# A change to a kernel

A Trainium2 kernel in Tile for eight cores. Each change is traced through the code before it is run; then its result is given, and at the end why.

## The inputs

From the reference program:

~~~python
kernel_name = 'mk_flamingo_gated_d1_seqx_r4_d47246'
~~~

The reference program's inputs, by name, type and shape, before any split over the cores:

~~~text
x: bfloat16 [4, 1024, 256]
ctx_1024: bfloat16 [4, 64, 256]
g_xattn: bfloat16 [1]
g_ffn: bfloat16 [1]
L0_xattn_Wq: bfloat16 [256, 256]
L0_xattn_Wk: bfloat16 [256, 256]
L0_xattn_Wv: bfloat16 [256, 256]
L0_xattn_gru_wih: bfloat16 [768, 256]
L0_xattn_gru_whh: bfloat16 [768, 256]
L0_xattn_gru_bih: bfloat16 [768]
L0_xattn_gru_bhh: bfloat16 [768]
L0_xattn_slot_norm_w: bfloat16 [256]
L0_xattn_input_norm_w: bfloat16 [256]
L0_ffn_gate_w: bfloat16 [16, 256]
L0_ffn_up_w: bfloat16 [16, 1024, 256]
L0_ffn_up_b: bfloat16 [16, 1024]
L0_ffn_gw: bfloat16 [16, 1024, 256]
L0_ffn_gb: bfloat16 [16, 1024]
L0_ffn_down_w: bfloat16 [16, 256, 1024]
L0_ffn_down_b: bfloat16 [16, 256]
L0_ffn_sh_gate_w: bfloat16 [512, 256]
L0_ffn_sh_up_w: bfloat16 [512, 256]
L0_ffn_sh_down_w: bfloat16 [256, 512]
~~~

## The kernel

This version passes the check below. Parts that the changes do not touch are left out, as marked.

~~~python
import math
import concourse.bass as bass
import concourse.tile as tile
from concourse import mybir
from concourse.libnrt import PhysicalAddress, get_dma_mask_from_physical, logical_to_physical_core_id
BF = mybir.dt.bfloat16
F16 = mybir.dt.float16
F32 = mybir.dt.float32
U32 = mybir.dt.uint32
ALU = mybir.AluOpType
ACT = mybir.ActivationFunctionType
AX = mybir.AxisListType
ET = mybir.EngineType
RG = [list(range(8))]
CORES = ("core_a", "core_b", "hbm")
EDGES = (-16.02, -6.0, -3.0, -1.5, -0.5, 0.0, 0.4, 0.7, 0.9, 1.1, 1.3, 1.5, 1.8, 2.2, 3.0, 5.0, 9.0, 16.02)
ROUNDS = 5
CAP = 96
def input_shard_spec():
    return {
        "x": (None, CORES, None),
        "L0_ffn_up_w": (CORES, None, None),
        "L0_ffn_up_b": (CORES, None),
        "L0_ffn_gw": (CORES, None, None),
        "L0_ffn_gb": (CORES, None),
        "L0_ffn_down_w": (CORES, None, None),
        "L0_ffn_down_b": (CORES, None),
    }
def kernel(tc, ins, outs):
    nc = tc.nc
    hd = nc.dram_tensor("hd_rows", [4096, 256], F16)
    dd = [nc.dram_tensor(f"dd_rows{e}", [4096, 256], BF) for e in range(3)]
    with tc.sbuf_pool(name="cst", bufs=1) as P, tc.sbuf_pool(name="wk", bufs=2) as W, \
            tc.psum_pool(name="ps", bufs=1) as PS:
        with tc.manual_schedule(engines={ET.PE, ET.Activation, ET.DVE, ET.Pool, ET.SP}):
            body(tc, nc, ins, outs[0], hd, dd, P, W, PS)
def body(tc, nc, ins, out, hd, dd, P, W, PS):
    V, A, G, T, S = nc.vector, nc.scalar, nc.gpsimd, nc.tensor, nc.sync
    BUFS = {"r": 2, "z": 2, "hn": 2, "m": 1, "wt": 1}
    def ps(tag, shape, dt=F32):
        return PS.tile(shape, dt, tag=tag, name=f"ps_{tag}", bufs=BUFS[tag])
    def after(d, target, why):
        tc.add_manual_dep(d.ins, target.ins.name, mybir.DependencyInfo(
            mybir.DependencyClass.Sync, mybir.DependencyReason.DATA), reason=why)
    def rowsplit(ap):
        return ap.rearrange("(c p) f -> p c f", p=128)
    ctx_sb = P.tile([128, 2, 256], BF, name="ctx_sb")
    S.dma_start(out=ctx_sb[:], in_=ins["ctx_1024"][:, :, :].rearrange("(i j) m f -> (j m) i f", i=2))
    x_sb = P.tile([128, 4, 256], BF, name="x_sb")
    for i in range(2):
        S.dma_start(out=x_sb[:, 2 * i:2 * i + 2, :], in_=ins["x"][2 * i:2 * i + 2, :, :].rearrange("b p f -> p b f"))
    wk_sb = P.tile([128, 2, 256], BF, name="wk_sb")
    A.dma_start(out=wk_sb[:], in_=rowsplit(ins["L0_xattn_Wk"][:, :]))
    wq_sb = P.tile([128, 2, 256], BF, name="wq_sb")
    A.dma_start(out=wq_sb[:], in_=rowsplit(ins["L0_xattn_Wq"][:, :]))
    wih_sb = P.tile([128, 6, 256], BF, name="wih_sb")
    whh_sb = P.tile([128, 6, 256], BF, name="whh_sb")
    wv_sb = P.tile([128, 2, 256], BF, name="wv_sb")
    rows = P.tile([4, 128], BF, name="rows")
    rowsb = P.tile([12, 128], BF, name="rowsb")
# ... lines 61 to 67 left out
    bhn_row = P.tile([1, 256], BF, name="bhn_row")
    S.dma_start(out=bhn_row[:], in_=ins["L0_xattn_gru_bhh"][512:768].rearrange("(o f) -> o f", o=1))
    g_row = P.tile([1, 2], BF, name="g_row")
    S.dma_start(out=g_row[0:1, 0:1], in_=ins["g_xattn"][:].rearrange("(o f) -> o f", o=1))
    S.dma_start(out=g_row[0:1, 1:2], in_=ins["g_ffn"][:].rearrange("(o f) -> o f", o=1))
    gate_sb = P.tile([16, 256], BF, name="gate_sb")
    S.dma_start(out=gate_sb[:], in_=ins["L0_ffn_gate_w"][:, :])
    shg_sb = P.tile([128, 4, 256], BF, name="shg_sb")
    shu_sb = P.tile([128, 4, 256], BF, name="shu_sb")
    shd_sb = P.tile([128, 2, 512], BF, name="shd_sb")
    S.dma_start(out=shg_sb[:], in_=rowsplit(ins["L0_ffn_sh_gate_w"][:, :]))
    S.dma_start(out=shu_sb[:], in_=rowsplit(ins["L0_ffn_sh_up_w"][:, :]))
    rows2 = P.tile([32, 128], BF, name="rows2")
    db_row = P.tile([128, 2, 256], BF, name="db_row")
    raww = P.tile([128, 2, 2, 8, 256], BF, name="raww", tag="big0")
    upw, gww = raww[:, 0], raww[:, 1]
    dww = P.tile([128, 2, 2, 1024], BF, name="dww", tag="big2")
    wbf = P.tile([128, 512], BF, name="wbf")
    V.memset(wbf[:], 0.0)
    ones32 = P.tile([128, 128], F32, name="ones32")
    G.memset(ones32[:], 1.0)
    id32 = P.tile([128, 128], F32, name="id32")
    G.affine_select(out=id32[:], in_=ones32[:], compare_op=ALU.is_equal, fill=0.0, base=0,
                    pattern=[[-1, 128]], channel_multiplier=1)
    mhalf = P.tile([128, 8], F32, name="mhalf")
    G.memset(mhalf[:], -0.5)
    tiny = P.tile([128, 2], F32, name="tiny")
    V.memset(tiny[:], 0.0)
    A.activation(tiny[:, 0:1], tiny[:, 1:2], ACT.Tanh)
    onesc = P.tile([128, 1], F16, name="onesc")
    V.memset(onesc[:], 1.0)
    onesf = P.tile([128, 128], F16, name="onesf")
    G.memset(onesf[:], 1.0)
    onesbf = P.tile([128, 128], BF, name="onesbf")
    V.memset(onesbf[:], 1.0)
    idbf = P.tile([128, 128], BF, name="idbf")
    V.tensor_copy(idbf[:], id32[:])
    id16 = P.tile([128, 128], F16, name="id16")
    V.tensor_copy(id16[:], id32[:])
    idh16 = P.tile([128, 128], F16, name="idh16")
    V.tensor_scalar(idh16[:], id32[:], 0.5, None, op0=ALU.mult)
    ones1 = P.tile([1, 512], BF, name="ones1")
    V.memset(ones1[:], 1.0)
    def keep_warm(n, tag="wt"):
        p = ps(tag, [128, 512])
        for _ in range(n):
            T.matmul(p[:], lhsT=wbf[:, 0:128], rhs=wbf[:], start=True, stop=True)
    keep_warm(7)
    junk = P.tile([128, 256], BF, name="junk")
    cs = P.tile([128, 2], F32, name="cs")
    for i in range(2):
        V.scalar_tensor_tensor(junk[:], ctx_sb[:, i, :], 1.0, ctx_sb[:, i, :], op0=ALU.mult, op1=ALU.mult, accum_out=cs[:, i:i + 1])
    vc = P.tile([128, 2], F32, name="vc")
    V.tensor_scalar(vc[:], cs[:], 1.0 / 256, 1e-6, op0=ALU.mult, op1=ALU.add)
    cr = P.tile([128, 2], F32, name="cr")
    G.tensor_tensor(cr[:], vc[:], mhalf[:, 0:2], op=ALU.pow)
    st6 = P.tile([128, 4, 6], F32, name="st6")
    mv = P.tile([128, 4, 2], F32, name="mv")
# ... lines 126 to 129 left out
    vx5t = P.tile([128, 4], F32, name="vx5")
    vx5 = vx5t[:]
    V.tensor_scalar(vx5, mv[:, :, 1], 1e-5, None, op0=ALU.add)
    rstdt = P.tile([128, 4], F32, name="rstd")
    rstd = rstdt[:]
    G.tensor_tensor(rstd, vx5, mhalf[:, 0:4], op=ALU.pow)
    wihT = P.tile([128, 2, 768], BF, name="wihT")
    whhT = P.tile([128, 2, 768], BF, name="whhT")
    def gruT(src, c, tag):
        p = ps(tag, [128, 6, 128], BF)
        for q in range(6):
            T.transpose(p[:, q, :], src[:, q, 128 * c:128 * (c + 1)], idbf[:])
        return p[:].rearrange("p q f -> p (q f)")
    pn = P.tile([128, 2, 256], F16, name="pn")
    for i in range(2):
        A.activation(pn[:, i, :], ctx_sb[:, i, :], ACT.Identity, scale=cr[:, i:i + 1])
    gq = P.tile([128, 2, 256], F16, name="gq")
# ... lines 147 to 151 left out
    cols = P.tile([128, 16], F32, name="cols")
    wslot16 = P.tile([128, 2], F32, name="wslot16")
# ... lines 154 to 161 left out
    pnT = P.tile([128, 2, 256], F16, name="pnT")
    for c in range(2):
        A.activation(pnT[:, c, :], pp[c][:], ACT.Identity, scale=cols[:, 2 + c:3 + c])
    pwv = ps("wt", [128, 2, 256], BF)
# ... lines 166 to 168 left out
    wvT = P.tile([128, 2, 256], BF, name="wvT")
    A.copy(wvT[:].rearrange("p c f -> p (c f)"), pwv[:].rearrange("p c f -> p (c f)"))
    at = P.tile([128, 2, 256], F16, name="at")
# ... lines 172 to 176 left out
    s0 = P.tile([128, 4, 256], F16, name="s0")
    for b in range(4):
        V.tensor_scalar(s0[:, b, :], x_sb[:, b, :], mv[:, b, 0:1], rstd[:, b:b + 1], op0=ALU.subtract, op1=ALU.mult)
    ms0 = P.tile([128, 4], F32, name="ms0")
# ... lines 181 to 183 left out
    rs = W.tile([128, 4], F32, name="rs")
    G.tensor_tensor(rs[:], ms0[:], mhalf[:, 0:4], op=ALU.pow)
    sl0 = P.tile([128, 2, 512], F16, name="sl0")
# ... lines 187 to 194 left out
    VT = P.tile([128, 2, 256], F16, name="VT")
# ... lines 196 to 203 left out
    xT = P.tile([128, 2, 512], BF, name="xT")
    sl = sl0
    brz = P.tile([128, 4], F32, name="brz")
    tg = P.tile([128, 2], F32, name="tg")
    zh = P.tile([128, 2, 2], F16, name="zh")
    G.memset(zh[:], 0.0)
    eps4 = P.tile([1, 4], F32, name="eps4")
    G.memset(eps4[:], 1024e-6)
    ablk = P.tile([128, 2, 2, 128], F16, name="ablk")
    G.memset(ablk[:], 0.0)
    vp = P.tile([128, 2, 768], F16, name="vp")
    def zero_piece(k):
        e, i = k // 4, k % 4
        return S.dma_start(out=dd[e][1024 * i:1024 * (i + 1), :].rearrange("(p k a) f -> p k (a f)", p=128, k=4),
                           in_=wbf[:].unsqueeze(1).to_broadcast([128, 4, 512]))
    shgT = P.tile([128, 2, 512], BF, name="shgT")
    shuT = P.tile([128, 2, 512], BF, name="shuT")
    shdT = P.tile([128, 4, 256], BF, name="shdT")
    ugT = P.tile([128, 2, 2, 2, 1024], BF, name="ugT", tag="big3")
    upT, gwT = ugT[:, 0], ugT[:, 1]
    dwT = P.tile([128, 2, 8, 256], BF, name="dwT")
    def filler(name, tag, eng):
        p = ps(tag, [128, 8, 128], BF)
        flat = p[:].rearrange("p q f -> p (q f)")
        if name in ("shg", "shu"):
            src, dst = (shg_sb, shgT) if name == "shg" else (shu_sb, shuT)
            for c in range(2):
                for q in range(4):
                    T.transpose(p[:, 4 * c + q, :], src[:, q, 128 * c:128 * (c + 1)], idbf[:])
            d = dst[:].rearrange("p c f -> p (c f)")
        elif name == "xT":
            for c in range(2):
                for b in range(4):
                    T.transpose(p[:, 4 * c + b, :], x_sb[:, b, 128 * c:128 * (c + 1)], idbf[:])
            d = xT[:].rearrange("p c f -> p (c f)")
        elif name == "shd":
            for f in range(4):
                for q in range(2):
                    T.transpose(p[:, 2 * f + q, :], shd_sb[:, q, 128 * f:128 * (f + 1)], idbf[:])
            d = shdT[:].rearrange("p f d -> p (f d)")
        else:
            kind, e, k = name
            if kind == "d":
# ... lines 247 to 249 left out
                d = dwT[:, e, 4 * k:4 * k + 4, :].rearrange("p f d -> p (f d)")
            else:
                src, dst = (upw, upT) if kind == "u" else (gww, gwT)
                for q in range(8):
                    T.transpose(p[:, q, :], src[:, e, q, 128 * k:128 * (k + 1)], idbf[:])
                d = dst[:, e, k, :]
        return lambda: eng(d, flat)
    def values(i):
        for n0, n1 in ((0, 512), (512, 768)):
            p = ps("r" if n0 == 0 else "z", [128, 512])
            for j in range(2):
                T.matmul(p[:, 0:n1 - n0], lhsT=VT[:, j, 128 * i:128 * (i + 1)], rhs=wihT[:, j, n0:n1], start=j == 0, stop=j == 1)
            (V.tensor_copy if i == 0 else A.copy)(vp[:, i, n0:n1], p[:, 0:n1 - n0])
    gw18 = P.tile([128, 2, 18], BF, name="gw18")
    gsq = P.tile([128, 2, 16], BF, name="gsq")
    ax = P.tile([128, 4, 18], F32, name="ax")
    wsum = P.tile([128, 16], F32, name="wsum")
    nrm = P.tile([128, 16], F32, name="nrm")
    lsend = P.tile([128, 8, 10], F32, name="lsend")
    def gate_weights():
        pgt = ps("wt", [128, 2, 16], BF)
        for c in range(2):
            T.transpose(pgt[:, c, :], gate_sb[:, 128 * c:128 * (c + 1)], idbf[0:16, 0:16])
        G.memset(gw18[:, :, 16:18], 1.0 / 256)
        V.tensor_copy(gw18[:, :, 0:16], pgt[:])
        V.scalar_tensor_tensor(gsq[:], gw18[:, :, 0:16], 1.01, gw18[:, :, 0:16], op0=ALU.mult, op1=ALU.mult)
    nsq = P.tile([128, 18], F32, name="nsq")
# ... lines 277 to 290 left out
    def gate_norms():
        phalf = P.tile([128, 16], F32, name="phalf")
        G.memset(phalf[:], 0.5)
        G.tensor_tensor(nrm[:], nsq[:, 0:16], phalf[:], op=ALU.pow)
        G.tensor_copy(lsend[:, :, 8:10], nrm[:].rearrange("p (s e) -> p s e", e=2))
    def fill(name, tag="wt", eng=A.copy):
        return filler(name, tag, eng)
    sq = None
    rc = {}
    for it in range(3):
        pm = ps("m", [128, 512])
        psc = pm[:, 0:256].rearrange("p (b m) -> p b m", b=4)
        if it > 0:
# ... lines 304 to 307 left out
            ms = W.tile([128, 4], F32, name="ms")
            V.tensor_scalar(ms[:], pm[:, 256:260], 1.0 / 256, 1e-6, op0=ALU.mult, op1=ALU.add)
            rs = W.tile([128, 4], F32, name="rs")
# ... lines 311 to 314 left out
        def hid(tag, f0, c, bias):
            p = ps(tag, [128, 512])
            for j in range(2):
                T.matmul(p[:], lhsT=whhT[:, j, f0 + 128 * c:f0 + 128 * (c + 1)], rhs=sl[:, j, :], start=j == 0, stop=j == 1 and not bias)
            if bias:
                T.matmul(p[:], lhsT=bhn_row[0:1, 128 * c:128 * (c + 1)], rhs=ones1[:], start=False, stop=True)
            return p
        if it == 0:
            pwih.append(gruT(wih_sb, 1, "hn"))
            prb = ps("wt", [128, 12], BF)
            T.transpose(prb[:], rowsb[:], idbf[0:12, 0:12])
        else:
            if it == 1:
                gate_sums()
            else:
                routing_consts_a(rc, P, V, id32)
            gr = [hid("r", 0, 0, False)]
            if it == 1:
                keep_warm(2)
        sc = W.tile([128, 4, 64], F32, name="sc")
        pt = []
        for i in range(2):
            V.tensor_mul(sc[:, 2 * i:2 * i + 2], psc[:, 2 * i:2 * i + 2], rs[:, 2 * i:2 * i + 2].unsqueeze(2).to_broadcast([128, 2, 64]))
        if it == 0:
            V.tensor_copy(wihT[:, 1, :], pwih[1])
        for i in range(2):
            p = ps("m" if i == 0 else "z", [128, 128])
            T.transpose(p[:], sc[:, 2 * i:2 * i + 2, :].rearrange("p b m -> p (b m)"), id32[:])
            pt.append(p)
        st = W.tile([128, 4], F32, name="st")
        ex = W.tile([128, 2, 128], F16, name="ex")
        for i in range(2):
            V.tensor_reduce(st[:, i:i + 1], pt[i][:], axis=AX.X, op=ALU.max, negate=True)
        for i in range(2):
            A.activation(ex[:, i, :], pt[i][:], ACT.Exp, bias=st[:, i:i + 1], accum_out=st[:, 2 + i:3 + i])
        ev = W.tile([128, 8, 4], F32, name="ev")
# ... lines 351 to 354 left out
        stb = W.tile([128, 2], F32, name="stb")
        V.tensor_scalar(stb[:], st[:, 0:2], -10.0 * math.log(2.0), None, op0=ALU.add)
        if it == 0:
            pwhh = [gruT(whh_sb, c, "hn") for c in range(2)]
            A.copy(whhT[:, 0, :], pwhh[0])
            V.tensor_copy(whhT[:, 1, :], pwhh[1])
            V.tensor_copy(cols[:, 4:16], prb[:])
# ... lines 362 to 365 left out
            V.tensor_scalar(brz[:], brz[:], 0.5, None, op0=ALU.mult)
            gr = [hid("r", 0, c, False) for c in range(2)]
            gn, gz = [], []
        else:
            if it == 1:
                routing_consts_pool(rc, P, G, ones32)
                gate_norms()
            else:
                routing_consts_b(rc, P, V, id32)
            gr.append(hid("r", 0, 1, False))
            fill(("u", 0, 0) if it == 1 else ("d", 0, 1), "wt", V.tensor_copy)()
            gn = [hid("hn", 512, 0, True)]
        pu_ = ps("m", [128, 512])
        T.matmul(pu_[:, 0:4], lhsT=ones32[0:1, :], rhs=eps4[:], start=True, stop=False, skip_group_check=True)
        xe = W.tile([128, 2, 8], F32, name="xe")
        for i in range(2):
            cmb = A.activation(xe[:, i, :], ev[:, :, i], ACT.Exp, bias=stb[:, i:i + 1], scale=-1.0)
        zs = W.tile([128, 2, 8], F32, name="zs")
        zt = W.tile([128, 2], F32, name="zt")
# ... lines 385 to 389 left out
        for i in range(2):
            T.matmul(pu_[:, 2 * i:2 * i + 2], lhsT=ex[:, i, :], rhs=zh[:, i, :], start=False, stop=True, skip_group_check=True)
        ri = W.tile([128, 4], F16, name="ri")
        with nc.allow_low_precision(reason="fp16 normaliser feeds an fp16 matmul"):
            V.reciprocal(ri[:], pu_[:, 0:4])
        zi = W.tile([128, 2], F32, name="zi")
        V.reciprocal(zi[:], zt[:])
        rb = W.tile([128, 4, 64], F16, name="rb")
        V.tensor_copy(rb[:], ri[:].unsqueeze(2).to_broadcast([128, 4, 64]))
        e2 = W.tile([128, 2, 128], F16, name="e2")
        for i in range(2):
            V.tensor_scalar(e2[:, i, :], ex[:, i, :], zi[:, i:i + 1], None, op0=ALU.mult)
        gn.append(hid("hn", 512, 0 if it == 0 else 1, True))
        pR = pu_[:, 256:512].rearrange("p (i t) -> p i t", i=2)
        for i in range(2):
            T.matmul(pR[:, i, :], lhsT=rb[:, 2 * i:2 * i + 2, :].rearrange("p j m -> p (j m)"), rhs=id16[:], start=True, stop=True)
        if it == 0:
            gn.append(hid("hn", 512, 1, True))
        else:
            gz = [hid("z", 256, c, False) for c in range(2)]
        for j in range(2):
            V.tensor_mul(ablk[64 * j:64 * (j + 1), :, j, :], e2[64 * j:64 * (j + 1)], pR[64 * j:64 * (j + 1)])
        if it == 2:
            routing_consts_c(rc, P, V, id32)
        def gx(p, f0, first):
            for i in range(2):
                T.matmul(p[:, 256 * i:256 * (i + 1)], lhsT=vp[:, i, f0:f0 + 128], rhs=ablk[:, i].rearrange("p j t -> p (j t)"),
                         start=first and i == 0, stop=True, skip_group_check=True)
        loads = []
        if it == 0:
# ... lines 420 to 424 left out
            loads.append(S.dma_start(out=rows2[16:32, :], in_=ins["L0_ffn_gb"][:, :].rearrange("e (c p) -> (e c) p", p=128)))
            loads.append(S.dma_start(out=db_row[:], in_=ins["L0_ffn_down_b"][:, :].unsqueeze(0).to_broadcast([128, 2, 256])))
            loads.append(zero_piece(0))
        elif it == 1:
            loads.append(S.dma_start(out=upw[:, 1], in_=rowsplit(ins["L0_ffn_up_w"][1])))
            loads.append(S.dma_start(out=gww[:, 1], in_=rowsplit(ins["L0_ffn_gw"][1])))
            loads.append(S.dma_start(out=dww[:, 1], in_=rowsplit(ins["L0_ffn_down_w"][1])))
            for k in (1, 2):
                loads.append(zero_piece(k))
        else:
            for k in (3, 4, 5, 6, 7):
                loads.append(zero_piece(k))
        for d in loads:
            after(d, cmb, "keep the queues free for the statistics")
        def act(name, p, func, bias, scale):
            t = W.tile([128, 512], F16, name=name, bufs=1)
            A.activation(t[:], p[:], func, bias=bias, scale=scale)
            return t
        for c in range(2):
            gx(gr[c], 128 * c, False)
        if it == 0:
            gz = [hid("z", 256, c, False) for c in range(2)]
        for c in range(2):
            gx(gz[c], 256 + 128 * c, False)
        tr = [act(f"tr{c}", gr[c], ACT.Tanh, brz[:, c:c + 1], 0.5) for c in range(2)]
        px_, u = [], []
# ... lines 451 to 456 left out
        for c in range(2):
            t = W.tile([128, 512], F16, name=f"u{c}", bufs=1)
            V.scalar_tensor_tensor(t[:], tr[c][:], 1.0, gn[c][:], op0=ALU.add, op1=ALU.mult)
            T.matmul(px_[c][:], lhsT=idh16[:], rhs=t[:], start=False, stop=True, skip_group_check=True)
        evs = [fill(win[0], "wt"), fill(win[1], "hn"), fill(win[2], "hn")]
        n_, zq, wq_ = [], [], []
        for c in range(2):
            tz = act(f"tz{c}", gz[c], ACT.Tanh, brz[:, 2 + c:3 + c], 0.5)
            n_.append(act(f"n{c}", px_[c], ACT.Tanh, cols[:, 8 + c:9 + c], 1.0))
            wc = W.tile([128, 512], F16, name=f"wc{c}", bufs=1)
# ... lines 467 to 469 left out
        nsl = W.tile([128, 2, 512], F16, name="sl")
        if it < 2:
            evs.append(fill(win[3], "r"))
        keep_warm(3, "z")
        sq = W.tile([128, 2, 512], F16, name="sq", bufs=1)
        if it == 2:
            xs = W.tile([128, 2, 512], F16, name="xs", bufs=1)
        zcs = [W.tile([128, 512], F16, name=f"zc{c}", bufs=1) for c in range(2)]
        for c in range(2):
# ... lines 479 to 486 left out
            if c == 0:
                A.activation(sq[:, 0, :], nsl[:, 0, :], ACT.Square)
                if it == 2:
                    G.tensor_mul(xs[:, 0, :], nsl[:, 0, :], xT[:, 0, :])
            else:
                V.tensor_mul(sq[:, 1, :], nsl[:, 1, :], nsl[:, 1, :])
                if it == 2:
# ... lines 494 to 499 left out
        if it == 1:
            mx2 = P.tile([128, 4], F32, name="mx2")
            V.tensor_scalar(mx2[:], mv[:, :, 0], 2.0, None, op0=ALU.mult)
            tgc = P.tile([128, 3], F32, name="tgc")
# ... lines 504 to 516 left out
    for b in range(4):
        for c in range(2):
            T.transpose(pf[b // 2][:, b % 2, 128 * c:128 * (c + 1)], sl[:, c, 128 * b:128 * (b + 1)], id16[:])
    keep_warm(9)
    v1 = P.tile([128, 4], F32, name="v1")
    V.scalar_tensor_tensor(v1[:], pq[:, :, 16], tg[:, 0:1], mx2[:], op0=ALU.mult, op1=ALU.add)
    v3 = P.tile([128, 4], F32, name="v3")
    V.scalar_tensor_tensor(v3[:], pss[:, 0, :], tgc[:, 2:3], vx5, op0=ALU.mult, op1=ALU.add)
    v2 = P.tile([128, 4], F32, name="v2")
    V.scalar_tensor_tensor(v2[:], v1[:], tgc[:, 0:1], pq[:, :, 16], op0=ALU.mult, op1=ALU.mult)
    v4 = P.tile([128, 4], F32, name="v4")
    V.scalar_tensor_tensor(v4[:], pss[:, 1, :], tgc[:, 1:2], v3[:], op0=ALU.mult, op1=ALU.add)
    v5 = P.tile([128, 4], F32, name="v5")
    V.tensor_add(v5[:], v4[:], v2[:])
    v6 = P.tile([128, 4], F32, name="v6")
    G.tensor_scalar(v6[:], v5[:], 1e-5, None, op0=ALU.max)
    r1 = P.tile([128, 4], F32, name="r1")
    G.tensor_tensor(r1[:], v6[:], mhalf[:, 0:4], op=ALU.pow)
    rl = P.tile([128, 4, 17], F32, name="rl")
    V.scalar_tensor_tensor(rl[:], pq[:, :, 0:17], tg[:, 0:1], ax[:, :, 0:17], op0=ALU.mult, op1=ALU.add)
    mw = P.tile([128, 4, 16], F32, name="mw")
    V.tensor_mul(mw[:], rl[:, :, 16:17].to_broadcast([128, 4, 16]), wsum[:].unsqueeze(1).to_broadcast([128, 4, 16]))
    V.tensor_sub(mw[:], rl[:, :, 0:16], mw[:])
    x1 = P.tile([128, 4, 256], F32, name="x1")
    def x1_rows(b):
        V.scalar_tensor_tensor(x1[:, b, :], pf[b // 2][:, b % 2, :], tg[:, 0:1], x_sb[:, b, :], op0=ALU.mult, op1=ALU.add)
    x1_rows(0)
    V.tensor_mul(lsend[:, :, 0:8].rearrange("p s (b e) -> p s b e", e=2),
                 mw[:].rearrange("p b (s e) -> p s b e", e=2),
                 r1[:].unsqueeze(1).unsqueeze(3).to_broadcast([128, 8, 4, 2]))
    L = P.tile([128, 8, 10], F32, name="L")
    with tc.collective(replica_groups=RG, shared_outs=[L[:]], sems=1) as cc:
        (sem,) = cc.sems
        inc = cc.remote_dma_broadcast_einops(L[:], lsend[:], remote_sem=sem, rearrange="R p S f -> S p R f")
        cc.wait_inc(sem, inc, acquire=[L[:]])
    nm1 = P.tile([128, 4], F32, name="nm1")
    V.scalar_tensor_tensor(nm1[:], rl[:, :, 16], -1.0, r1[:], op0=ALU.mult, op1=ALU.mult)
    h16 = P.tile([128, 4, 256], F16, name="h16")
    for b in range(1, 4):
        x1_rows(b)
    for b in range(4):
        if b < 2:
            A.activation(h16[:, b, :], x1[:, b, :], ACT.Identity, bias=nm1[:, b:b + 1], scale=r1[:, b:b + 1])
        else:
            G.tensor_scalar(h16[:, b, :], x1[:, b, :], r1[:, b:b + 1], nm1[:, b:b + 1], op0=ALU.mult, op1=ALU.add)
    plr = [ps("z", [128, 2, 128]) for _ in range(2)]
    lx = P.tile([128, 4, 8, 2, 8], F32, name="lx")
    for b in range(4):
        (V.tensor_copy if b % 2 == 0 else A.copy)(lx[:, b], L[:, :, 2 * b:2 * b + 2].unsqueeze(3).to_broadcast([128, 8, 2, 8]))
        T.transpose(plr[b // 2][:, b % 2, :], lx[:, b].rearrange("p r e j -> p (r e j)"), id32[:])
    keep_warm(6)
    lrt = P.tile([128, 512], F32, name="lrt")
    lr = lrt[:]
    A.copy(lrt[:, 0:256], plr[0][:].rearrange("p b t -> p (b t)"))
    pidx, it512, it32, scst, ustr, c17, crow, one32, _ = rc["pool"]
    jm2, em32, jm4 = rc["a"]
    j1, j0 = rc["b"]
    edw, k17, emat, esel = rc["c"]
    nj = P.tile([128, 2], F32, name="nj")
    nP = P.tile([128, 1], F32, name="nP")
    V.scalar_tensor_tensor(nj[:], em32[:], 1.0, L[:, 0, 8:10], op0=ALU.mult, op1=ALU.mult, accum_out=nP[:])
    t2 = W.tile([128, 2], F32, name="t2")
    V.tensor_scalar(t2[:], j0[:], nP[:, 0:1], None, op0=ALU.mult)
    edn = P.tile([128, 2, 17], F32, name="edn")
    V.tensor_scalar(edn[:], edw[:], nP[:, 0:1], None, op0=ALU.mult)
    V.tensor_copy(lrt[:, 256:512], plr[1][:].rearrange("p b t -> p (b t)"))
    scr = P.tile([128, 512], F16, name="scr")
    scrA = P.tile([128, 512], BF, name="scrA")
    hT16 = P.tile([128, 2, 512], F16, name="hT16")
    acs = P.tile([128, 4, 512], BF, name="acs")
    pend = []
    with tc.collective(replica_groups=RG, shared_outs=[hd[:, :]], sems=1) as cc:
        (sem,) = cc.sems
        inc = cc.remote_dma_broadcast_einops(hd[:, :].rearrange("(R b p) f -> p R b f", R=8, b=4), h16[:], remote_sem=sem, repeat="R p b f -> S p R b f")
        cc.wait_inc(sem, inc, acquire=[hd[:, :]])
    def hT_mm():
        pT = ps("hn", [128, 2, 512], F16)
        for c in range(2):
            for b in range(4):
                T.transpose(pT[:, c, 128 * b:128 * (b + 1)], h16[:, b, 128 * c:128 * (c + 1)], id16[:])
        def rest():
            A.copy(hT16[:].rearrange("p c f -> p (c f)"), pT[:].rearrange("p c f -> p (c f)"))
        return rest
    def shared_mm(f):
        pgg, pu = ps("z", [128, 512]), ps("hn", [128, 512])
        for j in range(2):
            T.matmul(pgg[:], lhsT=shgT[:, j, 128 * f:128 * (f + 1)], rhs=hT16[:, j, :], start=j == 0, stop=j == 1)
        for j in range(2):
            T.matmul(pu[:], lhsT=shuT[:, j, 128 * f:128 * (f + 1)], rhs=hT16[:, j, :], start=j == 0, stop=j == 1)
        def rest():
            sg_ = W.tile([128, 512], F16, name="silu")
            A.activation(sg_[:], pgg[:], ACT.Silu)
            if f == 3:
                V.tensor_mul(acs[:, f, :], pu[:], sg_[:])
                return
            su_ = W.tile([128, 512], F16, name="shup")
            A.copy(su_[:], pu[:])
            G.tensor_mul(acs[:, f, :], su_[:], sg_[:])
        return rest
    els = P.tile([128, 4], F32, name="els")
    Lv = L[:, :, 0:8].rearrange("p r (b e) -> p e r b", e=2)
    vals = P.tile([128, 2, 65], F16, name="vals")
    cnt = [P.tile([128, 2], F32, name=f"cnt{r % 2}") if r < 2 else None for r in range(2)]
    stp = P.tile([128, ROUNDS, 2], F32, name="stp")
    jt2 = P.tile([128, ROUNDS, 2], F32, name="jt2")
    lo0 = P.tile([128, 2], F32, name="lo0")
    wd0 = P.tile([128, 1], F32, name="wd0")
    junk2 = P.tile([128, 2, 17], F32, name="junk2")
    lo = None
    for r in range(ROUNDS):
        ct = cnt[r % 2]
        A.activation(scrA[:], lr, ACT.Sign, bias=t2[:, 1:2], accum_out=ct[:, 1:2])
        V.tensor_scalar(scr[:], lr, t2[:, 0:1], None, op0=ALU.is_ge, op1=ALU.add, accum_out=ct[:, 0:1])
        for rest in pend:
            rest()
        pend = []
        if r == ROUNDS - 1:
            V.tensor_scalar(els[:, 2:4], esel[:], nlast[:, 0:1], None, op0=ALU.mult)
            pc = ps("m", [128, 2, 16])
            for e in range(2):
                T.matmul(pc[:, e, :], lhsT=ones1[0:1, 0:128], rhs=crow[:], start=e == 0, stop=False, skip_group_check=True)
            pls = ps("r", [128, 4])
            T.matmul(pls[:], lhsT=ones32[:], rhs=els[:], start=True, stop=True)
            c32 = W.tile([128, 2, 2, 8], F16, name="c32")
            V.tensor_mul(c32[:], jm4[:], ct[:].unsqueeze(1).unsqueeze(3).to_broadcast([128, 2, 2, 8]))
            T.matmul(pc[:].rearrange("p e q -> p (e q)"), lhsT=onesf[:], rhs=c32[:].rearrange("p e k j -> p (e k j)"),
                     start=False, stop=True, skip_group_check=True)
            evf = fill(("g", 1, 1), "wt")
            V.tensor_copy(vals[:, :, 32:64].rearrange("p e (r b) -> p e r b", r=8), Lv)
            V.tensor_copy(vals[:, :, 64], pidx[:].to_broadcast([128, 2]))
            elb = P.tile([128, 4], F32, name="elb")
            V.tensor_copy(elb[:], pls[:])
            k32 = W.tile([128, 2, 16], F32, name="k32")
            kk2 = W.tile([128, 2], F32, name="kk2")
            for e in range(2):
                V.tensor_scalar(k32[:, e], pc[:, e], 511.5, None, op0=ALU.is_ge, op1=ALU.add, accum_out=kk2[:, e:e + 1])
            thr2 = P.tile([128, 2], F32, name="thr2")
            V.tensor_mul(thr2[:], kk2[:], elb[:, 0:2])
            V.tensor_add(thr2[:], thr2[:], elb[:, 2:4])
            break
        pc = ps("m", [128, 16])
        T.matmul(pc[:], lhsT=ones1[0:1, 0:128], rhs=crow[:], start=True, stop=False)
        c16 = W.tile([128, 16], F16, name="c16")
        V.tensor_mul(c16[:].rearrange("p (k j) -> p k j", k=2), jm2[:], ct[:].unsqueeze(2).to_broadcast([128, 2, 8]))
        T.matmul(pc[:], lhsT=emat[:].rearrange("p r e j -> p (r e j)"), rhs=c16[:], start=False, stop=True)
        if r == 0:
            pend.append(hT_mm())
        elif r < 4:
            pend.append(shared_mm(r - 1))
        if r not in (1, 2):
            keep_warm(2)
        if r == 1:
            G.tensor_scalar(stp[:, :, 0], c17[:], wd0[:, 0:1], None, op0=ALU.mult)
            G.tensor_scalar(stp[:, :, 1], stp[:, :, 0], -1.0, None, op0=ALU.mult)
            G.tensor_scalar(jt2[:, :, 0], stp[:, :, 0], j1[:, 0:1], None, op0=ALU.mult)
            G.tensor_scalar(jt2[:, :, 1], stp[:, :, 1], j1[:, 3:4], None, op0=ALU.mult)
            G.tensor_scalar(els[:, 0:2], esel[:], stp[:, ROUNDS - 1, 0:1], None, op0=ALU.mult)
        elif r > 1:
            nl = W.tile([128, 2], F32, name="nl")
            V.scalar_tensor_tensor(nl[:], stp[:, r - 1, :], kk[:, 0:1], lo[:], op0=ALU.mult, op1=ALU.add)
            lo = nl
        if 0 < r < ROUNDS - 1:
            l2 = W.tile([128, 2], F32, name="l2")
            V.tensor_add(l2[:], lo[:], jt2[:, r + 1, :])
        if r == 0:
# ... lines 682 to 686 left out
            t2 = W.tile([128, 2], F32, name="t2")
            V.scalar_tensor_tensor(t2[:], j1[:, 1:3], wd0[:, 0:1], lo0[:], op0=ALU.mult, op1=ALU.add)
            continue
        k16 = W.tile([128, 16], F32, name="k16")
        kk = W.tile([128, 1], F32, name="kk")
        V.tensor_scalar(k16[:], pc[:], 511.5, None, op0=ALU.is_ge, op1=ALU.add, accum_out=kk[:])
        if r < ROUNDS - 1:
            t2 = W.tile([128, 2], F32, name="t2")
            V.scalar_tensor_tensor(t2[:], stp[:, r, :], kk[:, 0:1], l2[:], op0=ALU.mult, op1=ALU.add)
        if r == ROUNDS - 2:
            nlast = P.tile([128, 1], F32, name="nlast")
            V.scalar_tensor_tensor(nlast[:], stp[:, r, 0:1], kk[:, 0:1], lo[:, 0:1], op0=ALU.mult, op1=ALU.add)
    evf()
    msk = P.tile([128, 2, 32], F16, name="msk")
    V.tensor_tensor(msk[:].rearrange("p e (r b) -> p e r b", r=8), Lv, thr2[:].unsqueeze(2).unsqueeze(3).to_broadcast([128, 2, 8, 4]), op=ALU.is_ge)
    pos = P.tile([128, 2, 32], F16, name="pos")
    pb = []
    V.tensor_tensor_scan(pos[:].rearrange("p e t -> p (e t)"), one32[:], msk[:].rearrange("p e t -> p (e t)"), 0.0, op0=ALU.mult, op1=ALU.add)
    for e in range(2):
        p = ps("m" if e == 0 else "hn", [128, 2])
        for k in range(2):
            T.matmul(p[:, k:k + 1], lhsT=ustr[:, k, :], rhs=pos[:, e, 31:32], start=True, stop=True)
        pb.append(p)
    idx, scor, xg = [], [], []
    pvs = []
    for e in range(2):
        gb_ = W.tile([128, 512], F16, name="geb")
        ge_ = W.tile([128, 512], F16, name="gee")
        V.tensor_scalar(vals[:, e, 0:32], pos[:, e, :], pb[e][:, 0:1], None, op0=ALU.add)
        V.tensor_scalar(gb_[:], it512[:], pb[e][:, 0:1], None, op0=ALU.is_ge)
        V.tensor_scalar(ge_[:], it512[:], pb[e][:, 1:2], -1.0, op0=ALU.is_ge, op1=ALU.mult)
        if e == 0:
            evf = fill(("d", 1, 0), "hn")
        pv = ps("r" if e == 0 else "z", [128, 4, 65])
        for s in range(4):
            T.matmul(pv[:, s, :], lhsT=gb_[:, 128 * s:128 * (s + 1)], rhs=vals[:, e, :], start=True, stop=False)
            T.matmul(pv[:, s, :], lhsT=ge_[:, 128 * s:128 * (s + 1)], rhs=vals[:, e, :], start=False, stop=True)
        if e == 1:
            keep_warm(3, "hn")
        cm = W.tile([128, 4, 32], F32, name="cm")
        V.tensor_tensor(cm[:], pv[:, :, 0:32], scst[:].unsqueeze(2).to_broadcast([128, 4, 32]), op=ALU.is_le)
        tt = P.tile([128, 4], F32, name=f"tt{e}")
        V.tensor_reduce(tt[:], cm[:], axis=AX.X, op=ALU.add)
        ix = P.tile([128, 4], U32, name=f"ix{e}")
        V.scalar_tensor_tensor(ix[:], tt[:], 128.0, pv[:, :, 64], op0=ALU.mult, op1=ALU.add)
        idx.append(ix)
        pvs.append((pv, tt))
        g = P.tile([128, 4, 256], F16, name=f"xg{e}")
        for s in range(4):
            G.indirect_dma_start(out=g[:, s, :], out_offset=None, in_=hd[:, :],
                                 in_offset=bass.IndirectOffsetOnAxis(ap=ix[:, s:s + 1], axis=0))
        xg.append(g)
        if e == 1:
            posv = pos[:, 1, :].rearrange("p (r b) -> p r b", r=8)
            e8 = P.tile([128, 8], F16, name="e8")
            V.memset(e8[:], 0.0)
            V.tensor_copy(e8[:, 1:8], posv[:, 0:7, 3])
            d8 = P.tile([128, 8], F16, name="d8")
            V.tensor_sub(d8[:], posv[:, :, 3], e8[:])
            pb8 = ps("hn", [128, 16])
            T.matmul(pb8[:, 0:8], lhsT=ustr[:, 0, :], rhs=d8[:], start=True, stop=True)
            T.matmul(pb8[:, 8:16], lhsT=onesf[:], rhs=d8[:], start=True, stop=True)
        evf()
        if e == 0:
            evf = shared_mm(3)
    evf = fill(("d", 1, 1), "wt")
    pr2 = ps("m", [128, 32], BF)
    T.transpose(pr2[:], rows2[:], idbf[0:32, 0:32])
    cols2 = P.tile([128, 32], F32, name="cols2")
    A.copy(cols2[:], pr2[:])
    cb32 = rc["cb"]
    cqs = []
    csend = P.tile([128, 8, 2], F32, name="csend")
    def one_hot(e):
        cq = P.tile([128, 4, 32], F32, name=f"cq{e}")
        V.tensor_tensor(cq[:], it32[:].unsqueeze(1).to_broadcast([128, 4, 32]), pvs[e][1][:].unsqueeze(2).to_broadcast([128, 4, 32]), op=ALU.is_equal)
        cqs.append(cq)
    def scores(e):
        cw = W.tile([128, 4, 32], F32, name="cw")
        V.tensor_mul(cw[:], cqs[e][:], pvs[e][0][:, :, 32:64])
        sl_ = P.tile([128, 4], F32, name=f"sl_{e}")
        V.tensor_reduce(sl_[:], cw[:], axis=AX.X, op=ALU.add)
        sc_ = P.tile([128, 4], F32, name=f"sc_{e}")
        A.activation(sc_[:], sl_[:], ACT.Tanh, scale=0.5)
        scor.append(sc_)
    b8 = P.tile([128, 8], F32, name="b8")
    V.scalar_tensor_tensor(b8[:], pb8[:, 0:8], -1.0, e8[:], op0=ALU.add, op1=ALU.subtract)
    rk16 = P.tile([128, 32], F16, name="rk16")
    V.tensor_add(rk16[:].rearrange("p (r b) -> p r b", r=8), posv, b8[:].unsqueeze(2).to_broadcast([128, 8, 4]))
    prk = ps("r", [128, 4, 32])
    for q in range(4):
        T.matmul(prk[:, q, :], lhsT=gb_[:, 128 * q:128 * (q + 1)], rhs=rk16[:], start=True, stop=False)
        T.matmul(prk[:, q, :], lhsT=ge_[:, 128 * q:128 * (q + 1)], rhs=rk16[:], start=False, stop=True)
    mx8 = P.tile([128, 1], F32, name="mx8")
    V.tensor_reduce(mx8[:], pb8[:, 8:16], axis=AX.X, op=ALU.max)
    V.tensor_scalar(csend[:, :, 1], mx8[:].to_broadcast([128, 8]), CAP + 0.5, None, op0=ALU.is_ge)
    rk = P.tile([128, 4], F32, name="rk")
    tok1 = P.tile([128, 4, 32], F32, name="tok1")
    ixf = P.tile([128, 4], F32, name="ixf")
    def ranks():
        cw = W.tile([128, 4, 32], F32, name="cw")
        V.tensor_mul(cw[:], cqs[1][:], prk[:])
        V.tensor_reduce(rk[:], cw[:], axis=AX.X, op=ALU.add)
    def tokens():
        V.tensor_tensor(tok1[:], cb32[:].rearrange("p r b -> p (r b)").unsqueeze(1).to_broadcast([128, 4, 32]),
                        pvs[1][0][:, :, 64:65].to_broadcast([128, 4, 32]), op=ALU.add)
        V.scalar_tensor_tensor(ixf[:], pvs[1][1][:], 128.0, pvs[1][0][:, :, 64], op0=ALU.mult, op1=ALU.add)
    own8 = P.tile([128, 4, 8], F16, name="own8")
    rowc = P.tile([128, 4], U32, name="rowc")
    orank = P.tile([128, 4, 128], F16, name="orank")
    crv = P.tile([128, 8, 2], F32, name="crv")
    late = P.tile([128, 8, 768], BF, name="late", tag="big2")
    oh, p1t = late[:, :, 0:512], late[:, :, 512:768]
    flag = []
    def slot_codes_a():
        G.tensor_mul(tok1[:], tok1[:], cqs[1][:])
        with nc.allow_low_precision(reason="integers up to 512"):
            V.tensor_reduce(own8[:], tok1[:].rearrange("p s (r b) -> p s r b", r=8), axis=AX.X, op=ALU.add)
        for q in range(4):
            G.tensor_scalar(orank[:, q, :], it512[:, 0:128], rk[:, q:q + 1], None, op0=ALU.is_equal)
    def slot_codes_b():
# ... lines 808 to 811 left out
        cd = P.tile([128, 4], F32, name="cd")
# ... lines 813 to 821 left out
        fm = P.tile([128, 4], F32, name="fm")
        G.tensor_tensor(fm[:], crv[:, 0:4, 1], crv[:, 4:8, 1], op=ALU.add)
        G.tensor_tensor(fm[:, 0:2], fm[:, 0:2], fm[:, 2:4], op=ALU.add)
        fi = P.tile([128, 1], U32, name="fi")
# ... lines 826 to 829 left out
    acb = P.tile([128, 2, 8, 512], BF, name="acb", tag="big1")
    xgT = [P.tile([128, 2, 512], F16, name=f"xgT{e}") for e in range(2)]
    def gathered(e, h, tag):
        px = ps(tag, [128, 2, 256], F16)
        for s in range(2):
            for c in range(2):
                T.transpose(px[:, c, 128 * s:128 * (s + 1)], xg[e][:, 2 * h + s, 128 * c:128 * (c + 1)], id16[:])
        A.copy(xgT[e][:, :, 256 * h:256 * (h + 1)], px[:])
    def chunk(e, f, t0=0, n=512, tags=("r", "z")):
        pu, pgg = ps(tags[0], [128, 512]), ps(tags[1], [128, 512])
        for j in range(2):
            T.matmul(pgg[:, 0:n], lhsT=gwT[:, e, j, 128 * f:128 * (f + 1)], rhs=xgT[e][:, j, t0:t0 + n], start=j == 0, stop=j == 1)
        for j in range(2):
            T.matmul(pu[:, 0:n], lhsT=upT[:, e, j, 128 * f:128 * (f + 1)], rhs=xgT[e][:, j, t0:t0 + n], start=j == 0, stop=j == 1)
        sg_ = W.tile([128, 512], F16, name="silu")
        A.activation(sg_[:, 0:n], pgg[:, 0:n], ACT.Silu, bias=cols2[:, 16 + 8 * e + f:17 + 8 * e + f])
        V.scalar_tensor_tensor(acb[:, e, f, t0:t0 + n], pu[:, 0:n], cols2[:, 8 * e + f:8 * e + f + 1], sg_[:, 0:n], op0=ALU.add, op1=ALU.mult)
    sep = P.tile([128, 8], F32, name="sep")
    def down(e):
        scat = []
        for s in range(4):
            p = ps("hn", [128, 256])
            dbs = W.tile([128, 256], F16, name="dbs")
            V.tensor_scalar(dbs[:], db_row[:, e, :], scor[e][:, s:s + 1], None, op0=ALU.mult)
# ... lines 854 to 856 left out
            V.scalar_tensor_tensor(y, p[:], scor[e][:, s:s + 1], dbs[:], op0=ALU.mult, op1=ALU.add)
            d = G.indirect_dma_start(out=dd[e][:, :], out_offset=bass.IndirectOffsetOnAxis(ap=(idx[0] if e == 0 else rowc)[:, s:s + 1], axis=0),
                                     in_=y, in_offset=None)
            G.memset(sep[:, s:s + 1], 0.0)
            for o in scat:
                tc.declare_no_dep(d.ins, o.ins, reason="an expert's slots name distinct rows")
            scat.append(d)
        return scat
    def fence(scat):
        w = G.memset(sep[:, 4:5], 0.0)
        for d in scat:
            after(w, d, "all rows are in place before they are sent")
    ysb = [P.tile([128, 4, 256], BF, name=f"ysb{e}") for e in range(2)]
    p0t = P.tile([128, 8, 4, 256], BF, name="part0", tag="big0")
    p2t = P.tile([128, 8, 4, 256], BF, name="part2", tag="big3")
    one_hot(0)
    gathered(0, 0, "m")
    keep_warm(2, "hn")
    scores(0)
    evf()
    one_hot(1)
    scores(1)
    tokens()
    ranks()
    for h in range(2):
        for f in range(8):
            chunk(0, f, 256 * h, 256, ("r", "z") if f % 2 == 0 else ("hn", "wt"))
            if h == 0 and f == 3:
                gathered(0, 1, "m")
            if h == 0 and f == 5:
                slot_codes_a()
            if h == 1 and f == 0:
                slot_codes_b()
            if h == 1 and f in (2, 4):
                gathered(1, f // 2 - 1, "m")
            if h == 1 and f < 2:
                V.tensor_scalar(scor[f][:], scor[f][:], 0.5, 0.5, op0=ALU.mult, op1=ALU.add)
    def token_one_hots(x):
        V.tensor_scalar(oh[:, x, :], it512[:], crv[:, x, 0:1], None, op0=ALU.is_equal)
# ... lines 896 to 899 left out
    fin = P.tile([128, 4, 256], BF, name="fin")
# ... lines 901 to 911 left out
    def more_rows(cc, sem):
        ov = P.tile([128, 4], F32, name="ov")
        G.tensor_scalar(ov[:], rk[:], CAP - 0.5, None, op0=ALU.is_ge)
        G.tensor_mul(ysb[1][:], ysb[1][:], ov[:].unsqueeze(2).to_broadcast([128, 4, 256]))
        for q in range(4):
            G.indirect_dma_start(out=dd[2][:, :], out_offset=bass.IndirectOffsetOnAxis(ap=idx[1][:, q:q + 1], axis=0),
# ... lines 918 to 924 left out
        G.tensor_add(x1[:], x1[:], p2t[:, 0])
    sums = [ps("r" if b < 2 else "z", [128, 256]) for b in range(4)]
    for b in range(4):
        for f in range(4):
            T.matmul(sums[b][:], lhsT=acs[:, f, 128 * b:128 * (b + 1)], rhs=shdT[:, f, :], start=f == 0, stop=False)
    for b in range(4):
        V.tensor_add(p0t[:, 0:4, b, :], p0t[:, 0:4, b, :], p0t[:, 4:8, b, :])
        for r in range(4):
            T.matmul(sums[b][:], lhsT=idbf[:], rhs=p0t[:, r, b, :], start=False, stop=False)
    keep_warm(3)
    got = P.tile([128, 8, 1], F32, name="got")
    with tc.collective(replica_groups=RG, shared_outs=[p1t, p2t[:], acb[:], got[:]], sems=7) as cc:
# ... lines 937 to 945 left out
        def combine(b):
            for r in range(8):
                T.matmul(sums[b][:], lhsT=oh[0:CAP, r, 128 * b:128 * (b + 1)], rhs=p1t[0:CAP, r, :], start=False, stop=r == 7)
            return V.scalar_tensor_tensor(fin[:, b, :], sums[b][:], tg[:, 1:2], x1[:, b, :], op0=ALU.mult, op1=ALU.add)
        for b in range(4):
            combine(b)
# ... lines 952 to 963 left out
def routing_consts_pool(rc, P, G, ones32):
    pidx = P.tile([128, 1], F32, name="pidx")
    G.iota(pidx[:], pattern=[[0, 1]], base=0, channel_multiplier=1, allow_small_or_imprecise_dtypes=True)
    it512 = P.tile([128, 512], F16, name="it512")
    G.iota(it512[:], pattern=[[1, 512]], base=0, channel_multiplier=0, allow_small_or_imprecise_dtypes=True)
    it32 = P.tile([128, 32], F32, name="it32")
    G.iota(it32[:], pattern=[[1, 32]], base=0, channel_multiplier=0, allow_small_or_imprecise_dtypes=True)
    scst = P.tile([128, 4], F32, name="scst")
    G.iota(scst[:], pattern=[[128, 4]], base=0, channel_multiplier=1, allow_small_or_imprecise_dtypes=True)
    ustr = P.tile([128, 2, 128], F16, name="ustr")
    for k, op in ((0, ALU.is_gt), (1, ALU.is_ge)):
        G.affine_select(out=ustr[:, k, :], in_=ones32[:], compare_op=op, fill=0.0, base=0, pattern=[[1, 128]], channel_multiplier=-1)
    c17 = P.tile([128, ROUNDS], F32, name="c17")
    for r in range(ROUNDS):
        G.memset(c17[:, r:r + 1], 17.0 ** -r)
    crow = P.tile([1, 16], BF, name="crow")
    G.memset(crow[0:1, 0:8], 0.0)
    G.memset(crow[0:1, 8:16], 2048.0)
    one32 = P.tile([128, 64], F16, name="one32")
    G.memset(one32[:], 1.0)
    G.memset(one32[:, 32:33], 0.0)
    edt = P.tile([128, 18], F32, name="edt")
    for k, v in enumerate(EDGES):
        G.memset(edt[:, k:k + 1], v)
    cb32 = P.tile([128, 8, 4], F32, name="cb32")
    G.iota(cb32[:], pattern=[[0, 8], [128, 4]], base=1, channel_multiplier=0, allow_small_or_imprecise_dtypes=True)
    rc["cb"] = cb32
    rc["pool"] = pidx, it512, it32, scst, ustr, c17, crow, one32, edt
def routing_consts_a(rc, P, V, id32):
    jm2 = P.tile([128, 2, 8], F32, name="jm2")
    jm32, jmh = jm2[:, 0], jm2[:, 1]
    V.tensor_reduce(jm32, id32[:].rearrange("p (q j) -> p j q", j=8), axis=AX.X, op=ALU.add)
    V.tensor_scalar(jmh, jm32, 0.5, None, op0=ALU.mult)
    em32 = P.tile([128, 2], F32, name="em32")
    V.tensor_reduce(em32[:], id32[:].rearrange("p (r e j) -> p e r j", e=2, j=8), axis=AX.XY, op=ALU.add)
    jm4 = P.tile([128, 2, 2, 8], F32, name="jm4")
    for e in range(2):
        V.tensor_scalar(jm4[:, e], jm2[:], em32[:, e:e + 1], None, op0=ALU.mult)
    rc["a"] = jm2, em32, jm4
def routing_consts_b(rc, P, V, id32):
    jm2, em32, _ = rc["a"]
# ... lines 1005 to 1007 left out
    j1 = P.tile([128, 4], F32, name="j1")
    jt = P.tile([128, 3, 8], F32, name="jt")
# ... lines 1010 to 1012 left out
    jr = P.tile([128, 3], F32, name="jr")
# ... lines 1014 to 1018 left out
    j0 = P.tile([128, 2], F32, name="j0")
# ... lines 1020 to 1022 left out
def routing_consts_c(rc, P, V, id32):
    em32 = rc["a"][1]
    edt = rc["pool"][8]
    edw = P.tile([128, 2, 17], F32, name="edw")
# ... lines 1027 to 1030 left out
    k17 = P.tile([128, 17], F32, name="k17")
    V.memset(k17[:, 16:17], 1.0)
    emat = P.tile([128, 8, 2, 8], F16, name="emat")
    V.tensor_copy(emat[:], em32[:].unsqueeze(1).unsqueeze(3).to_broadcast([128, 8, 2, 8]))
    esel = P.tile([128, 2], F32, name="esel")
    V.tensor_copy(esel[:, 0:1], id32[:, 0:1])
    V.tensor_copy(esel[:, 1:2], id32[:, 8:9])
    rc["c"] = edw, k17, emat, esel
~~~

## The check

Each version is built for the chip and then run in the instruction-level simulator with its race detector on. The run must end, and the outputs must be finite and agree with the reference within bounds. A version can fail by a data race, a semaphore race, a deadlock, NaN or inf, wrong values, a read of memory that it has not written, or a refusal by the build. The simulator fills memory that was never written with NaN and refuses most reads of bytes that still belong to an earlier tile. Tile gives a tile its slot at its first write; tiles of one tag take their slots in the order in which the code first writes them, while other ready work may be reordered; a deadlock over slots is found when the kernel is built. The race detector takes semaphore waits and drains, with what follows from them, as order. Queue order serves between TensorE's matmuls and transposes, except in the row-tile case below; on another engine it does not order a compute instruction's write after an earlier compute instruction's read, whatever the distance. It also counts as data races, when nothing orders them, two engines on one PSUM bank and 32-partition quadrant, reads included; two matmuls from different row tiles of one tiling mode into one bank and quadrant; and two Pool instructions in which different Q7 cores both read or both write the same 16 partitions, the cores being counted from each operand's start partition. A wait on an engine's compute instruction covers its earlier compute instructions. Most reads of SBUF or PSUM bytes last written under another tensor's name are refused, padding included.

## Change 1, to the kernel above

~~~diff
--- before.py
+++ after.py
@@ -552,18 +552,21 @@
     nm1 = P.tile([128, 4], F32, name="nm1")
     V.scalar_tensor_tensor(nm1[:], rl[:, :, 16], -1.0, r1[:], op0=ALU.mult, op1=ALU.mult)
     h16 = P.tile([128, 4, 256], F16, name="h16")
-    for b in range(1, 4):
-        x1_rows(b)
-    for b in range(4):
+    def h_rows(b):
         if b < 2:
             A.activation(h16[:, b, :], x1[:, b, :], ACT.Identity, bias=nm1[:, b:b + 1], scale=r1[:, b:b + 1])
         else:
             G.tensor_scalar(h16[:, b, :], x1[:, b, :], r1[:, b:b + 1], nm1[:, b:b + 1], op0=ALU.mult, op1=ALU.add)
-    plr = [ps("z", [128, 2, 128]) for _ in range(2)]
+    for b in range(1, 3):
+        x1_rows(b)
+    h_rows(0)
+    h_rows(2)
+    plr = [ps("z", [128, 2, 128]), ps("z", [128, 1, 128]), ps("r", [128, 1, 128])]
     lx = P.tile([128, 4, 8, 2, 8], F32, name="lx")
     for b in range(4):
         (V.tensor_copy if b % 2 == 0 else A.copy)(lx[:, b], L[:, :, 2 * b:2 * b + 2].unsqueeze(3).to_broadcast([128, 8, 2, 8]))
-        T.transpose(plr[b // 2][:, b % 2, :], lx[:, b].rearrange("p r e j -> p (r e j)"), id32[:])
+        T.transpose(plr[max(b - 1, 0)][:, b if b < 2 else 0, :], lx[:, b].rearrange("p r e j -> p (r e j)"), id32[:])
+    x1_rows(3)
     keep_warm(6)
     lrt = P.tile([128, 512], F32, name="lrt")
     lr = lrt[:]
@@ -579,7 +582,10 @@
     V.tensor_scalar(t2[:], j0[:], nP[:, 0:1], None, op0=ALU.mult)
     edn = P.tile([128, 2, 17], F32, name="edn")
     V.tensor_scalar(edn[:], edw[:], nP[:, 0:1], None, op0=ALU.mult)
-    V.tensor_copy(lrt[:, 256:512], plr[1][:].rearrange("p b t -> p (b t)"))
+    for b in (2, 3):
+        V.tensor_copy(lrt[:, 128 * b:128 * (b + 1)], plr[b - 1][:, 0, :])
+    h_rows(3)
+    h_rows(1)
     scr = P.tile([128, 512], F16, name="scr")
     scrA = P.tile([128, 512], BF, name="scrA")
     hT16 = P.tile([128, 2, 512], F16, name="hT16")
@@ -606,12 +612,9 @@
         def rest():
             sg_ = W.tile([128, 512], F16, name="silu")
             A.activation(sg_[:], pgg[:], ACT.Silu)
-            if f == 3:
-                V.tensor_mul(acs[:, f, :], pu[:], sg_[:])
-                return
             su_ = W.tile([128, 512], F16, name="shup")
             A.copy(su_[:], pu[:])
-            G.tensor_mul(acs[:, f, :], su_[:], sg_[:])
+            (G if f < 2 else V).tensor_mul(acs[:, f, :], su_[:], sg_[:])
         return rest
     els = P.tile([128, 4], F32, name="els")
     Lv = L[:, :, 0:8].rearrange("p r (b e) -> p e r b", e=2)
@@ -661,9 +664,9 @@
         T.matmul(pc[:], lhsT=emat[:].rearrange("p r e j -> p (r e j)"), rhs=c16[:], start=False, stop=True)
         if r == 0:
             pend.append(hT_mm())
-        elif r < 4:
-            pend.append(shared_mm(r - 1))
-        if r not in (1, 2):
+        elif 1 < r < 4:
+            pend.append(shared_mm(r - 2))
+        if r != 2:
             keep_warm(2)
         if r == 1:
             G.tensor_scalar(stp[:, :, 0], c17[:], wd0[:, 0:1], None, op0=ALU.mult)
@@ -707,12 +710,19 @@
         for k in range(2):
             T.matmul(p[:, k:k + 1], lhsT=ustr[:, k, :], rhs=pos[:, e, 31:32], start=True, stop=True)
         pb.append(p)
+        if e == 0:
+            pv0 = ps("z", [128, 32])
+            T.matmul(pv0[:], lhsT=id16[:], rhs=pos[:, e, :], start=True, stop=False)
+            T.matmul(pv0[:], lhsT=ustr[:, 0, :], rhs=pos[:, e, 31:32].to_broadcast([128, 32]), start=False, stop=True)
     idx, scor, xg = [], [], []
     pvs = []
     for e in range(2):
         gb_ = W.tile([128, 512], F16, name="geb")
         ge_ = W.tile([128, 512], F16, name="gee")
-        V.tensor_scalar(vals[:, e, 0:32], pos[:, e, :], pb[e][:, 0:1], None, op0=ALU.add)
+        if e == 0:
+            A.copy(vals[:, e, 0:32], pv0[:])
+        else:
+            V.tensor_scalar(vals[:, e, 0:32], pos[:, e, :], pb[e][:, 0:1], None, op0=ALU.add)
         V.tensor_scalar(gb_[:], it512[:], pb[e][:, 0:1], None, op0=ALU.is_ge)
         V.tensor_scalar(ge_[:], it512[:], pb[e][:, 1:2], -1.0, op0=ALU.is_ge, op1=ALU.mult)
         if e == 0:
@@ -722,7 +732,7 @@
             T.matmul(pv[:, s, :], lhsT=gb_[:, 128 * s:128 * (s + 1)], rhs=vals[:, e, :], start=True, stop=False)
             T.matmul(pv[:, s, :], lhsT=ge_[:, 128 * s:128 * (s + 1)], rhs=vals[:, e, :], start=False, stop=True)
         if e == 1:
-            keep_warm(3, "hn")
+            ev3 = shared_mm(3)
         cm = W.tile([128, 4, 32], F32, name="cm")
         V.tensor_tensor(cm[:], pv[:, :, 0:32], scst[:].unsqueeze(2).to_broadcast([128, 4, 32]), op=ALU.is_le)
         tt = P.tile([128, 4], F32, name=f"tt{e}")
@@ -748,7 +758,8 @@
             T.matmul(pb8[:, 8:16], lhsT=onesf[:], rhs=d8[:], start=True, stop=True)
         evf()
         if e == 0:
-            evf = shared_mm(3)
+            evf = shared_mm(2)
+    ev3()
     evf = fill(("d", 1, 1), "wt")
     pr2 = ps("m", [128, 32], BF)
     T.transpose(pr2[:], rows2[:], idbf[0:32, 0:32])
@@ -870,7 +881,11 @@
     p0t = P.tile([128, 8, 4, 256], BF, name="part0", tag="big0")
     p2t = P.tile([128, 8, 4, 256], BF, name="part2", tag="big3")
     one_hot(0)
-    gathered(0, 0, "m")
+    for s in range(2):
+        px = ps("hn" if s == 0 else "m", [128, 2, 128], F16)
+        for c in range(2):
+            T.transpose(px[:, c, :], xg[0][:, s, 128 * c:128 * (c + 1)], id16[:])
+        A.copy(xgT[0][:, :, 128 * s:128 * (s + 1)], px[:])
     keep_warm(2, "hn")
     scores(0)
     evf()
~~~

### Trace

1. Hunks in diff order.
- h16 rows are reordered through `h_rows`: 0 and 2 early, 3 and 1 late. `plr` becomes three PSUM tiles, tags z, z, r; `x1_rows(3)` follows the transposes.
- `lrt[:, 256:512]` is filled by two 128-column DVE copies, then `h_rows(3)` and `h_rows(1)` run.
- `shared_mm.rest` always copies `pu` on ACT and multiplies on Pool for f<2, on DVE otherwise.
- Rounds 2 and 3 issue `shared_mm(0)` and `shared_mm(1)`; round 1 issues none and gains `keep_warm(2)` on tag wt.
- New `pv0` (tag z, [128, 32]) forms vals for e=0 by two matmuls, and ACT copies it out.
- `shared_mm(2)` is issued after e=0 and `shared_mm(3)` inside e=1 (in place of `keep_warm(3, "hn")`), finished by `ev3()`.
- `gathered(0, 0, "m")` becomes two half-size transposes on tags hn and m.

2. `plr` indices. For b=0, `plr[0][:, 0]`; b=1, `max(0,0)=0`, so `plr[0][:, 1]`; b=2, `plr[1][:, 0]`; b=3, `plr[2][:, 0]`. `lrt[:, 0:256]` comes from `plr[0]`; the new copies put `plr[1]` in 256:384 and `plr[2]` in 384:512. All 512 columns are written before `lr` is first read by the Sign activation. The old layout is reproduced.

3. Is every x1 and h16 row written before its read? `x1_rows(0)` stays ahead; 1 and 2 run, then `h_rows(0)` (ACT) and `h_rows(2)` (Pool); `x1_rows(3)` precedes `h_rows(3)`. `nm1` precedes all. The four h16 rows are complete in the code before the broadcast of `h16[:]`, so the dependency tracking orders the send behind them.

4. Can the r tile of `plr` or the later `x1_rows(3)` lock up? The lines that allocate `pf`, `pq` and `pss` are left out. Whichever tags they hold, `x1_rows(3)` on DVE needs only `pf[1]`, `x_sb`, `tg` and queue predecessors. Those predecessors are the lx copies, which wait for L, not for any transpose of lx. If the z or r slot wanted is that of `pf[1]`, TensorE waits on DVE and DVE does not wait on TensorE. The first DVE instruction that needs `plr` is the lrt copy, later in the queue. No cycle.

5. Cross-core order. The L send uses `lsend`, finished before any moved line, so no core withholds L while it waits for a moved row. Pool's `h_rows(3)` waits for DVE's `x1_rows(3)`, which waits for L at most. The hd send comes after. This closes.

6. Rounds. r=0: pend = hT. r=1: its rest writes `hT16`; nothing is appended. r=2: pend is empty, then `shared_mm(0)` reads `hT16`, written in code at r=1. r=3: rest 0, then `shared_mm(1)`. r=4: rest 1, then the branch breaks. With f=2 and f=3 later, all four `acs` slices are written before `sums`. The wt tile of r=1 has no reader, and it is released before `fill(("g", 1, 1), "wt")`.

7. The rest function. `V.tensor_mul(acs[:, f, :], su_[:], sg_[:])` has two SBUF inputs, both from partition 0, so the quadrant hazard that the Trainium skill's VectorE page gives does not arise. Tags silu and shup have two slots each; shared 2 and shared 3 use two in turn, and reuse waits on the cross-engine reader.

8. `pv0` values. `id16.T @ pos[:, 0, :]` gives pos; `ustr[:, 0, :].T` times the broadcast column 31 gives the same prefix as `pb[0][:, 0:1]` in every column. The sum is fp32 in PSUM, integer, rounded to F16 once, as before. `start=True` then `start=False, stop=True` on the same [128, 32] output is an ordinary group: the Trainium skill's PSUM page has the first matmul clear the bits of its bank and the second add. `pb[0]` is in another bank. The step-0 moving operand only repeats a source; its later dim is a step within the partition. ACT may read PSUM. `vals[:, 0, 0:32]` is written before the pv matmuls that read it; columns 32:64 and 64 keep their writers.

9. z slots (two). First writes in order: `pv0`, shared 2 pgg, pv (e=1), shared 3 pgg. Shared 0 and 1 pgg are released by the rests at r=3 and r=4. `pv0` takes one slot, shared 2 the other; pv (e=1) takes `pv0`'s slot after the ACT copy. pv (e=1) lives until `tokens()`, so shared 3 pgg must have shared 2's slot. Its releasing Silu is called by `evf()` later in the code than `shared_mm(3)`. Does that Silu depend on anything behind shared 3 on TensorE? Its input is shared 2 pgg, already issued; ACT's queue before it holds the vals copy and the `("d", 1, 0)` evacuation, both fed by earlier TensorE work. TensorE stalls and ACT goes on: no cycle.

10. hn slots (two). Order: `pb[1]`, fill d, shared 2 pu, shared 3 pu, `pb8`. The fill is evacuated by `evf()` at e=0, so shared 2 pu takes its slot. Shared 3 pu takes `pb[1]`'s, after DVE's vals, gb_ and ge_ reads for e=1, which precede it. `pb8` is written before the code reaches `evf()`; it needs shared 2 pu, whose reader is now only `A.copy(su_[:], pu[:])`. That ACT copy needs neither `pb8` nor shared 3. Had DVE still read pu there, its queue too would only hold cm, tt, ix, e8 and d8 ahead, so no cycle either. `ev3()` then frees shared 3's pair.

11. r and m slots. `plr[2]` is freed by its lrt copy before `pls`; pv (e=0) and later `prk` follow as before. m: `pb[0]`, then `pr2`, freed by the cols2 copy, then the second px.

12. The split gather. s=0: px on hn, where shared 3's pu is gone; `pb8` may still hold the other slot, read by b8 and mx8 ahead of it. `keep_warm(2, "hn")` then takes a freed slot. px is [128, 2, 128] F16, unit step, even runs starting on 4 bytes, so the paired 2-byte transpose writes land right. Columns 0:128 and 128:256 of `xgT[0]` equal what `gathered(0, 0)` wrote. `gathered(0, 1, "m")` still fills 256:512 before h=1.

13. `evf` names: fill g, fill d, shared 2, then `ev3()` and fill (d, 1, 1) — each closure runs once. No new SBUF tile is added.

14. Weighing. No step left a fault. The riskiest access is shared 3's pgg taking shared 2's z slot before `evf()` in the code, with `pb8` behind it; `A.activation(sg_[:], pgg[:], ACT.Silu)` and `A.copy(su_[:], pu[:])` depend only on earlier TensorE work, which closes it. The residual doubt lies in the unseen tags of `pf`. The forecast is a pass.

Verdict before the run: it passes the check (chance of passing: 84 in 100).

### Result

The version passed the check.

## Why change 1 passed

A near version deadlocked:

~~~text
concourse.bass_interp.DeadlockException: Deadlock detected!
Tile ps_wt_1463 (needed by I-1464, InstMatmult from kernel.py::887) is waiting for a slot of tag 'wt' of pool 'ps' (bufs=1); all of that tag's slots are held by ps_wt_1415.
If the tiles on a line above must be live at the same time, raise bufs= for their tag or give some of them another tag.
Core 0, ins I-1465, InstMatmult from kernel.py::887 deadlocked waiting for instruction I-1464, InstMatmult from kernel.py::887 to start in instruction I-1465
Core 0, ins I-1466, InstTensorCopy from kernel.py::888 deadlocked waiting for instruction I-1465, InstMatmult from kernel.py::887 to complete in instruction I-1466
[cut]
~~~

From that version to this one:

~~~diff
--- before.py
+++ after.py
@@ -883,5 +883,5 @@
     one_hot(0)
     for s in range(2):
-        px = ps("wt" if s == 0 else "m", [128, 2, 128], F16)
+        px = ps("hn" if s == 0 else "m", [128, 2, 128], F16)
         for c in range(2):
             T.transpose(px[:, c, :], xg[0][:, s, 128 * c:128 * (c + 1)], id16[:])
~~~

The place most easily broken is the first half-size `px`, whose ACT copy stands ahead of a pending evacuation. `evf = fill(("d", 1, 1), "wt")` writes a `wt` tile, and its `A.copy` is issued only by the `evf()` after `scores(0)`. `BUFS` gives `wt` one slot.

In the near version `px` for s=0 asked for `wt`. Its transposes (I-1464, I-1465) needed the slot of `ps_wt_1415`, that fill's tile, the last `wt` tile that the printed code writes before it. The fill's `A.copy` came later on ACT than the `px` copy (I-1466), which waited for I-1465. ACT waits for TensorE, and TensorE for an ACT copy queued behind: a cycle. The message names the tag, the holder and the waits; the fill's copy is read from the code. The deadlock belongs to the slot rule in the check and to queue order in the code.

Here `px = ps("hn" if s == 0 else "m", ...)` avoids it. `hn` has two slots, with shared 3's `pu` and `pb8` last in them. `ev3()` issues `A.copy(su_[:], pu[:])` before `px`, so that slot frees with nothing behind `px`. `pb8` has its readers `b8` and `mx8` ahead too, so `keep_warm(2, "hn")` finds a slot. For s=1 the `m` slot frees by `A.copy(cols2[:], pr2[:])`, also earlier.

On a chip. No chip run of this version is shown, and a pass in the simulator leaves that open.

The trace in hindsight. The forecast was right. Step 12 decided it: "px on hn, where shared 3's pu is gone". It checked `hn`, but no step noted that the `("d", 1, 1)` tile still holds the single `wt` slot at that point; step 14 ranked the `z` slot of shared 3 as riskiest instead.

Step 10 is false in "its queue too would only hold cm, tt, ix, e8 and d8 ahead": for e=1 the DVE queue also holds `vals`, `gb_`, `ge_` and the `e8` memset. Its conclusion stands, since those need only earlier work.

Step 4 argued for whichever tags the left-out lines give `pf`, `pq` and `pss`, and step 14 kept a doubt over `pf`; the pass settles that doubt for the simulator.

To carry over. When a PSUM tile is moved to another tag in a kernel whose engines keep the written order (`manual_schedule`, as here), list the tiles of that tag still awaiting evacuation, and check that each evacuating copy is issued before the new tile's own copy on the same engine; with `bufs=1`, one `evf()` deferred past that copy closes a cycle.
